# A change to a kernel

A Trainium2 kernel in Tile for eight cores. Each change is traced through the code before it is run; then its result is given, and at the end why.

## The inputs

From the reference program:

~~~python
kernel_name = 'mk_early_fusion_d1_tok_img768_r4_5a510f'
~~~

The reference program's inputs, by name, type and shape, before any split over the cores:

~~~text
x: bfloat16 [32, 3, 96, 96]
txt: bfloat16 [32, 77, 192]
L0_tok_offset_w: bfloat16 [512, 3, 16, 16]
L0_tok_offset_b: bfloat16 [512]
L0_tok_dconv_w: bfloat16 [192, 3, 16, 16]
L0_tok_bn_gamma: bfloat16 [192]
L0_tok_bn_beta: bfloat16 [192]
L0_attn_W_qkv: bfloat16 [192, 576]
L0_attn_b_qkv: bfloat16 [576]
L0_ffn_slots: bfloat16 [64, 192]
L0_ffn_scale: bfloat16 [64]
L0_ffn_fc1_weight: bfloat16 [64, 192, 768]
L0_ffn_fc1_bias: bfloat16 [64, 768]
L0_ffn_fc2_weight: bfloat16 [64, 768, 192]
L0_ffn_fc2_bias: bfloat16 [64, 192]
L0_ffn_norm_weight: bfloat16 [192]
~~~

## The kernel

This version passes the check below.

~~~python
import numpy as np
import ml_dtypes
import concourse.bass as bass
from concourse import mybir
BF = mybir.dt.bfloat16
F32 = mybir.dt.float32
ACT = mybir.ActivationFunctionType
ALU = mybir.AluOpType
AX = mybir.AxisListType
ENG = mybir.EngineType
GROUPS = [list(range(8))]
CORES = ("core_a", "core_b", "hbm")
NB = 4
R = 2
XP = 100
TXT = 77
IMG = 36
T = IMG + TXT
D = 192
EPS = 1e-5
LOGEXP = "natural_log_exp_and_others"
GELU = "gelu_and_others"
def input_shard_spec():
    return {
        "x": (CORES, None, None, None),
        "txt": (CORES, None, None),
        "L0_ffn_fc1_weight": (CORES, None, None),
        "L0_ffn_fc1_bias": (CORES, None),
        "L0_ffn_fc2_weight": (CORES, None, None),
        "L0_ffn_fc2_bias": (CORES, None),
    }
C_ID, C_MASK, C_SEL, C_NSEL, C_PERM = 0, 128, 128 + T, 128 + T + 96, 128 + T + 192
C_END = C_PERM + T + 1
def _constants():
    real = np.array([(i % 6) * 6 + i // 6 for i in range(IMG)] + list(range(IMG, T)))
    t, s = real[:, None], real[None, :]
    mask = np.where(s >= t, np.float32(0.99) ** np.maximum(s - t, 0).astype(np.float32), 0.0) / np.sqrt(np.float32(D))
    c = np.zeros((128, C_END), dtype=np.float32)
    c[:, :128] = np.eye(128)
    c[:T, C_MASK:C_MASK + T] = mask
    for b in range(NB):
        for ho in range(6):
            for q in range(4):
                c[b * 32 + ho * 4 + q, C_SEL + q * 24 + ho * 4 + b] = 1.0
    c[:, C_NSEL:C_NSEL + 96] = -c[:, C_SEL:C_SEL + 96]
    c[np.arange(T), C_PERM + real] = 1.0
    return c.astype(ml_dtypes.bfloat16)
def kernel(tc, ins, outs):
    nc = tc.nc
    V, S, P, G = nc.vector, nc.scalar, nc.tensor, nc.gpsimd
    out = outs[0]
    x, txt = ins["x"], ins["txt"]
    consts_d = nc.inline_tensor(_constants(), name="consts")
    with tc.tile_pool(name="sb", bufs=1) as sb, \
            tc.tile_pool(name="wk", bufs=4) as wk, \
            tc.tile_pool(name="ps", bufs=1, space=bass.MemoryType.PSUM) as ps, \
            tc.manual_schedule(engines={ENG.Activation, ENG.DVE, ENG.PE}):
        def bank(n=512, dt=F32, parts=128, name="t"):
            return ps.tile([parts, n], dt, name=name, tag="t", bufs=3)
        def one(tag, n=512, parts=128):
            return ps.tile([parts, n], F32, name=tag, tag=tag)
        cst = sb.tile([128, C_END], BF, name="cst")
        nc.scalar.dma_start(out=cst[:, 0:128], in_=consts_d[:, 0:128])
        ow = sb.tile([128, 4, 768], BF, name="ow")
        for i, eng in enumerate((nc.sync, nc.scalar)):
            eng.dma_start(out=ow[:, 2 * i:2 * i + 2, :],
                          in_=ins["L0_tok_offset_w"][i * 256:(i + 1) * 256].rearrange("(q o) c h w -> o q (c h w)", q=2))
        ident = cst[:, 0:128]
        mask = cst[:T, C_MASK:C_MASK + T]
        sel = cst[:, C_SEL:C_SEL + 96]
        nsel = cst[:, C_NSEL:C_NSEL + 96]
        perm = cst[:T, C_PERM:C_PERM + T + 1]
        zt = sb.tile([128, 512], BF, name="zt")
        G.memset(zt[:], 0.0)
        st = sb.tile([128, 3, 768], BF, name="st")
        V.memset(st[:], 0.0)
        for b in range(NB):
            eng = (nc.sync, nc.scalar)[b % 2]
            p0 = b * 32
            xb = x[b].rearrange("c h w -> c (h w)")
            src = bass.AP(tensor=xb.tensor, offset=xb[0:1, 2 * 96:2 * 96 + 1].offset, ap=[[384, 22], [9216, 3], [1, 768]])
            eng.dma_start(out=st[p0 + 1:p0 + 23], in_=src)
        xe = x.rearrange("b c h w -> b c (h w)")
        nc.sync.dma_start(out=st[0:128:32, :, 192:768], in_=xe[:, :, 0:576])
        nc.scalar.dma_start(out=st[23:128:32, :, 0:576], in_=xe[:, :, 90 * 96:96 * 96])
        owT = sb.tile([97, 8, 512], BF, name="owT")
        nc.sync.dma_start(out=cst[:, 128:], in_=consts_d[:, 128:])
        nc.sync.dma_start(out=owT[96:97, 0, :], in_=ins["L0_tok_offset_b"].rearrange("(a n) -> a n", a=1))
        dw = sb.tile([96, 2, 768], BF, name="dw")
        nc.sync.dma_start(out=dw[:], in_=ins["L0_tok_dconv_w"].rearrange("(h o) c y x -> o h (c y x)", h=2))
        txs = sb.tile([TXT, NB, D], BF, name="txs")
        nc.sync.dma_start(out=txs[:], in_=txt.rearrange("b t d -> t b d"))
        slots = sb.tile([64, D], BF, name="slots")
        nc.sync.dma_start(out=slots[:], in_=ins["L0_ffn_slots"][:, :])
        sscale = sb.tile([64, 1], BF, name="sscale")
        nc.sync.dma_start(out=sscale[:], in_=ins["L0_ffn_scale"].rearrange("(s a) -> s a", a=1))
        wq = sb.tile([97, 2, 576], BF, name="wq")
        nc.sync.dma_start(out=wq[:96], in_=ins["L0_attn_W_qkv"].rearrange("(h p) n -> p h n", h=2))
        nc.sync.dma_start(out=wq[96:97, 0, :], in_=ins["L0_attn_b_qkv"].rearrange("(a n) -> a n", a=1))
        htok = sb.tile([T, NB, D], BF, name="htok")
        nc.sync.dma_start(out=htok[IMG:T], in_=txt.rearrange("b t d -> t b d"))
        gb = sb.tile([96, 2, 2], BF, name="gb")
        nc.sync.dma_start(out=gb[:, 0, :], in_=ins["L0_tok_bn_gamma"].rearrange("(h p) -> p h", h=2))
        nc.sync.dma_start(out=gb[:, 1, :], in_=ins["L0_tok_bn_beta"].rearrange("(h p) -> p h", h=2))
        nw = sb.tile([T, D], BF, name="nw")
        nc.sync.dma_start(out=nw[:], in_=ins["L0_ffn_norm_weight"].rearrange("(a n) -> a n", a=1).to_broadcast([T, D]))
        b2 = sb.tile([8, D], BF, name="b2")
        nc.sync.dma_start(out=b2[:], in_=ins["L0_ffn_fc2_bias"][:, :])
        w1 = sb.tile([97, 8, 2, 768], BF, name="w1")
        w2 = sb.tile([128, 8, 6, D], BF, name="w2")
        nc.sync.dma_start(out=w1[96:97, :, 0, :], in_=ins["L0_ffn_fc1_bias"].rearrange("(a s) n -> a s n", a=1))
        for s in range(8):
            nc.sync.dma_start(out=w1[:96, s], in_=ins["L0_ffn_fc1_weight"][s].rearrange("(h p) o -> p h o", h=2))
        for s in range(8):
            nc.sync.dma_start(out=w2[:, s], in_=ins["L0_ffn_fc2_weight"][s].rearrange("(p j) o -> p j o", j=6))
        S.preload_act_table_set(LOGEXP)
        epsv = sb.tile([128, 8], F32, name="epsv")
        eps_at = {}
        def const(val):
            if val not in eps_at:
                eps_at[val] = len(eps_at)
                V.memset(epsv[:, eps_at[val]:eps_at[val] + 1], val)
            return eps_at[val]
        SQ = float(np.sqrt(192.0))
        for val in (0.0, -1.0, EPS, EPS * EPS / (1 + EPS), D * EPS, float(np.log(SQ))):
            const(val)
        def rsqrt(dst, src, eps, np_, gain=1.0):
            i, g = const(eps), const(0.0 if gain == 1.0 else float(np.log(gain)))
            S.activation(dst, src, ACT.Ln, bias=epsv[:np_, i:i + 1])
            S.activation(dst, dst, ACT.Exp, scale=-0.5, bias=epsv[:np_, g:g + 1])
        def keep_warm(n, cols=512, tag="sacc0"):
            w = one(tag)
            for _ in range(n):
                P.matmul(w[:, 0:cols], zt[:, 0:128], zt[:, 0:cols], start=True, stop=True, skip_group_check=True)
        ones = sb.tile([T, 128], BF, name="ones")
        V.memset(ones[:], 1.0)
        XD = sb.tile([128, 8, 3, XP], BF, name="XD")
        YD = sb.tile([128, 7, 3, XP], BF, name="YD")
        XY = sb.tile([128, 7, 3, XP], BF, name="XY")
        for t_ in (XD, YD):
            f = t_[:].rearrange("p r c w -> p (r c) w")
            V.memset(f[:, :, 0:R], 0.0)
            V.memset(f[:, :, R + 95:XP], 0.0)
        xT = sb.tile([97, 6, 2, 4, 24], BF, name="xT")
        G.memset(xT[96:97, :, 0, 0, :], 1.0)
        ofz = sb.tile([128, 4, 6, 128], BF, name="ofz")
        G.memset(ofz[:], 0.0)
        xh = sb.tile([97, 2, NB, T], BF, name="xh")
        G.memset(xh[96:97, 0], 1.0)
        yr = sb.tile([97, 8, 2, 8, NB], BF, name="yr")
        G.memset(yr[96:97, :, 0], 1.0)
        keep_warm(8)
        owr = sb.tile([128, 4, 768], BF, name="owr")
        pts = []
        for o in range(4):
            V.tensor_copy(owr[:, o].rearrange("o (y c x) -> o y c x", c=3, y=16),
                          ow[:, o].rearrange("o (c y x) -> o y c x", c=3, y=16))
        for o in range(4):
            pt = bank(1024, BF)
            for k in range(8):
                P.transpose(pt[:96, k * 128:(k + 1) * 128], owr[:, o, k * 96:(k + 1) * 96], ident)
            (V.tensor_copy if o % 2 else S.copy)(owT[:96, :, o * 128:(o + 1) * 128],
                                                 pt[:96, :].rearrange("p (k o) -> p k o", k=8))
        def spread(t4):
            return t4[:].rearrange("p w h (y c x) -> p (h y) c w x", y=2, c=3)
        def win(t, r0, c0):
            return t[:, r0:r0 + 4, :, c0:c0 + 96].rearrange("p y c (w x) -> p y c w x", w=6)
        sacc = [one("sacc%d" % i) for i in range(3)]
        def accumulate(pr, first, last, m):
            for wo in range(6):
                for kh in range(2):
                    slot = (wo % 2) * 2 + kh
                    P.matmul(sacc[wo // 2][:96, slot * 96:slot * 96 + 96], pr[:, wo, kh, :], m,
                             start=first and slot == 0, stop=last, skip_group_check=True)
        pr0 = sb.tile([128, 6, 2, 96], BF, name="pr0")
        str_ = st[:].rearrange("p c (r w x) -> p r c w x", r=8, w=6)
        stv = st[:].rearrange("p c (r w) -> p c r w", r=8)
        for k in range(4):
            V.tensor_copy(spread(pr0)[:, k], str_[:, R + k])
        accumulate(pr0, True, False, sel)
        V.tensor_sub(YD[:, :, :, R:R + 96].rearrange("p r c w -> p c r w"), stv[:, :, 1:8], stv[:, :, 0:7])
        for i in (1, 0, 2):
            (V.tensor_copy if i == 1 else S.copy)(
                xT[:96, 2 * i:2 * i + 2].rearrange("p a b c d -> p (a b c d)"), sacc[i][:96, 0:384])
        offp = [one("off0"), one("off1")]
        d = sb.tile([128, 2, 384], BF, name="d")
        for qo in range(4):
            pt = bank(144)
            k = 0
            for q in range(4):
                for kh in range(2):
                    kk = 97 if k == 0 else 96
                    P.matmul(pt[:], owT[:kk, k, qo * 128:(qo + 1) * 128], xT[:kk, :, kh, q, :],
                             start=k == 0, stop=k == 7)
                    k += 1
            if qo == 1:
                V.tensor_sub(XD[:, :, :, R:R + 95].rearrange("p r c w -> p c r w"), stv[:, :, :, 1:96], stv[:, :, :, 0:95])
            if qo == 3:
                V.tensor_copy(XD[:, :, :, R - 1:R].rearrange("p r c w -> p c r w"), stv[:, :, :, 0:1])
                V.tensor_scalar(XD[:, :, :, R + 95:R + 96].rearrange("p r c w -> p c r w"), stv[:, :, :, 95:96], -1.0, None, op0=ALU.mult)
            (V.tensor_copy if qo % 2 else S.copy)(
                ofz[:, qo].rearrange("p w (b h q) -> p w h b q", b=4, h=8)[:, :, 0:6, :, qo],
                pt[:].rearrange("p (w h b) -> p w h b", w=6, h=6))
        V.tensor_sub(XY[:, :, :, 0:XP - 1], XD[:, 1:8, :, 0:XP - 1], XD[:, 0:7, :, 0:XP - 1])
        for wo in range(6):
            for qo in range(4):
                P.matmul(offp[wo // 4][:, (wo % 4) * 128:(wo % 4 + 1) * 128], ofz[:, qo, wo, :], ident, start=qo == 0, stop=qo == 3)
        dv = d[:].rearrange("p y (k w j) -> p y k w j", k=4, w=6)
        for yx in range(2):
            S.copy(dv[:, yx, :, 0:4], offp[0][:, 0:512].rearrange("p (w k j y) -> p y k w j", w=4, k=4, j=16)[:, yx])
            V.tensor_copy(dv[:, yx, :, 4:6], offp[1][:, 0:256].rearrange("p (w k j y) -> p y k w j", w=2, k=4, j=16)[:, yx])
        rp = sb.tile([128, 4, 2, 384], BF, name="rp")
        V.tensor_scalar(rp[:, 0], d[:], 0.0, 1.0, op0=ALU.max, op1=ALU.min)
        V.tensor_scalar(rp[:, 1], d[:], 0.0, -1.0, op0=ALU.min, op1=ALU.max)
        m1 = const(-1.0)
        S.activation(rp[:, 2], d[:], ACT.Relu, bias=epsv[:, m1:m1 + 1])
        S.activation(rp[:, 3], d[:], ACT.Relu, scale=-1.0, bias=epsv[:, m1:m1 + 1])
        wT = sb.tile([96, 8, D], BF, name="wT")
        dwr = sb.tile([96, 2, 768], BF, name="dwr")
        qT = sb.tile([96, 2, NB, T], BF, name="qT")
        kT = sb.tile([96, 2, NB, T], BF, name="kT")
        s1 = sb.tile([TXT, 2, NB], F32, name="s1")
        v1 = sb.tile([TXT, NB], F32, name="v1")
        g1 = sb.tile([TXT, NB], F32, name="g1")
        n1 = sb.tile([TXT, NB], F32, name="n1")
        junk = sb.tile([T, D], BF, name="junk")
        xt1 = sb.tile([TXT, NB, D], BF, name="xt1")
        ssq = sb.tile([64, 1], F32, name="ssq")
        sj = sb.tile([64, D], BF, name="sj")
        sl = sb.tile([64, D], BF, name="sl")
        slT = sb.tile([96, 2, 64], BF, name="slT")
        b2a = sb.tile([128, 8], BF, name="b2a")
        b2b = sb.tile([64, 8], BF, name="b2b")
        nws = sb.tile([T, D], BF, name="nws")
        for h in range(2):
            S.copy(dwr[:, h].rearrange("o (y c x) -> o y c x", c=3, y=16),
                   dw[:, h].rearrange("o (c y x) -> o y c x", c=3, y=16))
        def conv_weights(k4):
            pt = bank(1024, BF)
            for k in range(4):
                for h in range(2):
                    P.transpose(pt[:96, k * 192 + h * 96:k * 192 + h * 96 + 96],
                                dwr[:, h, (k4 * 4 + k) * 96:(k4 * 4 + k + 1) * 96], ident[:96, :96])
            S.copy(wT[:, k4 * 4:k4 * 4 + 4].rearrange("p k o -> p (k o)"), pt[:96, :768])
        def text_stats():
            for b in range(NB):
                S.activation(junk[:TXT], txs[:, b], ACT.Square, accum_out=s1[:, 1, b:b + 1])
                S.activation(junk[:TXT], txs[:, b], ACT.Copy, accum_out=s1[:, 0, b:b + 1])
            S.activation(sj[:], slots[:], ACT.Square, accum_out=ssq[:])
            S.mul(nws[:], nw[:], float((1.0 + EPS) ** -0.5))
        def text_rstd():
            V.tensor_scalar(n1[:], s1[:, 0], -1.0 / D, None, op0=ALU.mult)
            V.tensor_mul(v1[:], n1[:], n1[:])
            V.scalar_tensor_tensor(v1[:], s1[:, 1], 1.0 / D, v1[:], op0=ALU.mult, op1=ALU.subtract)
            V.tensor_scalar(ssq[:], ssq[:], 1e-10, None, op0=ALU.max)
            rsqrt(g1[:], v1[:], EPS, TXT)
            rsqrt(ssq[:], ssq[:], 0.0, 64)
        def text_norm():
            V.tensor_mul(n1[:], n1[:], g1[:])
            V.tensor_mul(ssq[:], ssq[:], sscale[:])
            for b in range(NB):
                S.activation(xt1[:, b], txs[:, b], ACT.Identity, scale=g1[:, b:b + 1], bias=n1[:, b:b + 1])
            S.activation(sl[:], slots[:], ACT.Copy, scale=ssq[:])
        def text_transpose():
            pt = bank(1024, BF)
            for h in range(2):
                for b in range(NB):
                    o0 = (h * NB + b) * 78
                    P.transpose(pt[:96, o0:o0 + TXT], xt1[:, b, h * 96:(h + 1) * 96], ident[:TXT, :TXT])
            S.copy(xh[:96, :, :, IMG:T], pt[:96, 0:8 * 78].rearrange("p (h b t) -> p h b t", h=2, b=NB)[:, :, :, 0:TXT])
            pt = bank(1024, BF)
            for h in range(2):
                P.transpose(pt[:96, h * 64:h * 64 + 64], sl[:, h * 96:(h + 1) * 96], ident[:64, :64])
            P.transpose(pt[:, 128:136], b2[:, 0:128], ident[:8, :8])
            P.transpose(pt[:64, 136:144], b2[:, 128:192], ident[:8, :8])
            S.copy(slT[:].rearrange("p h s -> p (h s)"), pt[:96, 0:128])
            S.copy(b2a[:], pt[:, 128:136])
            S.copy(b2b[:], pt[:64, 136:144])
        def text_qk(which):
            dst = (qT, kT)[which]
            for h in range(2):
                pq = bank(NB * TXT, parts=96)
                for c in range(2):
                    kk = 97 - c
                    o0 = which * D + h * 96
                    P.matmul(pq[:], wq[:kk, c, o0:o0 + 96], xh[:kk, c, :, IMG:T], start=c == 0, stop=c == 1)
                S.copy(dst[:, h, :, IMG:T], pq[:].rearrange("p (b t) -> p b t", b=NB))
        gaps = {0: lambda: conv_weights(0), 1: lambda: conv_weights(1), 2: text_stats, 5: text_rstd, 6: text_norm,
                9: text_transpose, 11: lambda: text_qk(0), 13: lambda: text_qk(1)}
        shift = [0, -1, 1, -2]
        wgt = sb.tile([128, 4, 4, 384], BF, name="wgt")
        terms = []
        for j in range(4):
            terms.append((win(XD, R, R + shift[j]), rp[:, j, 1, :], None, j == 3))
            terms.append((win(YD, R + shift[j], R), rp[:, j, 0, :], None, j == 3))
        for i in range(4):
            for j in range(4):
                terms.append((win(XY, R + shift[i], R + shift[j]), wgt[:, i, j, :], i if j == 0 else None, (i == 3) != (j == 3)))
        pool_terms = {2, 7, 11, 15, 19}
        for n, (img, w, wi, neg) in enumerate(terms):
            if wi is not None:
                V.tensor_mul(wgt[:, wi], rp[:, :, 1, :], rp[:, wi, 0, :].unsqueeze(1).to_broadcast([128, 4, 384]))
            on_pool = n in pool_terms
            pr = wk.tile([128, 6, 2, 96], BF, name="prp" if on_pool else "pr")
            wb = w.rearrange("p (k w x) -> p k w x", k=4, w=6).unsqueeze(2).to_broadcast([128, 4, 3, 6, 16])
            (G if on_pool else V).tensor_mul(spread(pr), img, wb)
            terms[n] = (pr, neg)
            order = {2: [], 4: [4, 2], 7: [], 9: [9, 7], 11: [], 13: [13, 11], 15: [], 17: [17, 15], 19: [], 21: [21, 19]}.get(n, [n])
            for m in order:
                accumulate(terms[m][0], False, n == len(terms) - 1, nsel if terms[m][1] else sel)
            if n in gaps:
                gaps[n]()
        sT = sb.tile([96, 6, 2, 4, 24], BF, name="sT")
        for i in range(3):
            (V.tensor_copy if i == 1 else S.copy)(
                sT[:, 2 * i:2 * i + 2].rearrange("p a b c d -> p (a b c d)"), sacc[i][:96, 0:384])
        yp = bank(288, parts=96)
        for h in range(2):
            for k in range(8):
                P.matmul(yp[:, h * 144:(h + 1) * 144], wT[:, k, h * 96:(h + 1) * 96],
                         sT[:, :, k % 2, k // 2, :], start=k == 0, stop=k == 7)
        bst = sb.tile([96, 12], F32, name="bst")
        bsr = sb.tile([96, 8, 12], F32, name="bsr")
        for h in range(2):
            V.bn_stats(bst[:, h * 6:(h + 1) * 6], yp[:, h * 144:(h + 1) * 144])
        keep_warm(18, tag="sacc0")
        with tc.collective(replica_groups=GROUPS, shared_outs=[bsr[:]], sems=1) as cc:
            inc = cc.remote_dma_broadcast_einops(bsr[:], bst[:], remote_sem=cc.sems[0], repeat="R p f -> S p R f")
            cc.wait_inc(cc.sems[0], inc, acquire=[bsr[:]])
        mv = sb.tile([96, 2, 2], F32, name="mv")
        for h in range(2):
            V.bn_aggr(mv[:, h], bsr[:, :, h * 6:(h + 1) * 6])
        bsc = sb.tile([96, 2], F32, name="bsc")
        bbi = sb.tile([96, 2], F32, name="bbi")
        rsqrt(bsc[:], mv[:, :, 1], EPS, 96)
        S.preload_act_table_set(GELU)
        V.tensor_mul(bsc[:], bsc[:], gb[:, 0, :])
        V.tensor_mul(bbi[:], mv[:, :, 0], bsc[:])
        V.tensor_sub(bbi[:], gb[:, 1, :], bbi[:])
        hT = sb.tile([96, 2, NB, IMG], BF, name="hT")
        for h in range(2):
            S.activation(hT[:, h].rearrange("p b i -> p i b"), yp[:, h * 144:(h + 1) * 144].rearrange("p (i b) -> p i b", b=NB),
                         ACT.Gelu, bias=bbi[:, h:h + 1], scale=bsc[:, h:h + 1])
        S.preload_act_table_set(LOGEXP)
        NI = NB * IMG
        sm = bank(NI, parts=96)
        for h in range(2):
            P.matmul(sm[:], ones[:96, :96], hT[:, h], start=h == 0, stop=h == 1)
        keep_warm(3, tag="sacc1")
        xc = sb.tile([96, 2, NI], BF, name="xc")
        sq = sb.tile([96, 2, NI], BF, name="sq")
        for h in range(2):
            V.scalar_tensor_tensor(xc[:, h], sm[:], -1.0 / D, hT[:, h].rearrange("p b t -> p (b t)"), op0=ALU.mult, op1=ALU.add)
        V.tensor_mul(sq[:], xc[:], xc[:])
        vr = bank(NI, parts=96)
        for h in range(2):
            P.matmul(vr[:], ones[:96, :96], sq[:, h], start=h == 0, stop=h == 1)
        pt = bank(1024, BF)
        for b in range(NB):
            for h in range(2):
                P.transpose(pt[:IMG, b * D + h * 96:b * D + h * 96 + 96], hT[:, h, b, :], ident[:96, :96])
        keep_warm(2, tag="sacc1")
        rs = sb.tile([96, NI], F32, name="rs")
        rsqrt(rs[:], vr[:], D * EPS, 96, SQ)
        S.copy(htok[0:IMG].rearrange("p b d -> p (b d)"), pt[:IMG, 0:NB * D])
        for h in range(2):
            V.tensor_mul(xh[:96, h, :, 0:IMG], xc[:, h].rearrange("p (b t) -> p b t", b=NB),
                         rs[:].rearrange("p (b t) -> p b t", b=NB))
        for which, dst in ((0, qT), (1, kT)):
            pq = bank(2 * NI, parts=96)
            for h in range(2):
                for c in range(2):
                    kk = 97 - c
                    o0 = which * D + h * 96
                    P.matmul(pq[:, h * NI:(h + 1) * NI], wq[:kk, c, o0:o0 + 96], xh[:kk, c, :, 0:IMG], start=c == 0, stop=c == 1)
            (S.copy if which else V.tensor_copy)(dst[:, :, :, 0:IMG], pq[:].rearrange("p (h b t) -> p h b t", h=2, b=NB))
        pairs = ((0, 1), (2, 3))
        v = sb.tile([T, NB, D], BF, name="v")
        pp = sb.tile([T, NB, T], BF, name="pp")
        for pr2, bs in enumerate(pairs):
            pv = one("sacc%d" % (1 + pr2), 384, T)
            for i, b in enumerate(bs):
                for c in range(2):
                    kk = 97 - c
                    P.matmul(pv[:, i * D:(i + 1) * D], xh[:kk, c, b, :], wq[:kk, c, 384:576], start=c == 0, stop=c == 1)
            scp = bank(2 * T, parts=T)
            for i, b in enumerate(bs):
                for c in range(2):
                    P.matmul(scp[:, i * T:(i + 1) * T], kT[:, c, b, :], qT[:, c, b, :], start=c == 0, stop=c == 1)
            S.copy(v[:, bs[0]:bs[0] + 2].rearrange("p b d -> p (b d)"), pv[:])
            V.tensor_mul(pp[:, bs[0]:bs[0] + 2], scp[:].rearrange("p (b s) -> p b s", b=2),
                         mask.unsqueeze(1).to_broadcast([T, 2, T]))
        h2p = [one("off0", parts=T), one("off1", parts=T)]
        for pr2, bs in enumerate(pairs):
            for i, b in enumerate(bs):
                o = h2p[pr2][:, i * D:(i + 1) * D]
                P.matmul(o, ident[:T, :T], htok[:, b, :], start=True, stop=False)
                P.matmul(o, pp[:, b, :], v[:, b, :], start=False, stop=True)
        keep_warm(8, tag="sacc1")
        h2 = sb.tile([T, NB, D], BF, name="h2")
        st2 = sb.tile([T, NB, 6], F32, name="st2")
        mv2 = sb.tile([T, NB, 2], F32, name="mv2")
        g2 = sb.tile([T, NB], F32, name="g2")
        xn = sb.tile([T, NB, D], BF, name="xn")
        tok = sb.tile([T, NB, D], BF, name="tok")
        nrm = sb.tile([T, NB], F32, name="nrm")
        tokT = sb.tile([96, 2, NB, T], BF, name="tokT")
        def hp(b):
            return h2p[b // 2][:, (b % 2) * D:(b % 2 + 1) * D]
        for bs in pairs:
            for b in bs:
                V.bn_stats(st2[:, b], hp(b))
                V.bn_aggr(mv2[:, b], st2[:, b])
            rsqrt(g2[:, bs[0]:bs[0] + 2], mv2[:, bs[0]:bs[0] + 2, 1], EPS * EPS / (1 + EPS), T)
        for bs in pairs:
            for b in bs:
                V.tensor_scalar(xn[:, b], hp(b), mv2[:, b, 0:1], g2[:, b:b + 1], op0=ALU.subtract, op1=ALU.mult)
                V.tensor_mul(xn[:, b], xn[:, b], nws[:])
                S.activation(junk[:], xn[:, b], ACT.Square, accum_out=nrm[:, b:b + 1])
        lst = [bank(2 * T, parts=64) for _ in range(2)]
        lts = [one("sacc0", 256, T), one("sacc2", 256, T)]
        dm = sb.tile([64, NB], F32, name="dm")
        dg = sb.tile([64, NB, 64], BF, name="dg")
        for pr2, bs in enumerate(pairs):
            bb = slice(bs[0], bs[0] + 2)
            V.tensor_scalar(nrm[:, bb], nrm[:, bb], 1e-10, None, op0=ALU.max)
            rsqrt(nrm[:, bb], nrm[:, bb], 0.0, T)
            pt = bank(1024, BF)
            for i, b in enumerate(bs):
                V.tensor_scalar(tok[:, b], xn[:, b], nrm[:, b:b + 1], None, op0=ALU.mult)
                for h in range(2):
                    o0 = (h * 2 + i) * 114
                    P.transpose(pt[:96, o0:o0 + T], tok[:, b, h * 96:(h + 1) * 96], ident[:T, :T])
            S.copy(tokT[:, :, bb, :], pt[:96, 0:4 * 114].rearrange("p (h b t) -> p h b t", h=2, b=2)[:, :, :, 0:T])
            for c in range(2):
                P.matmul(lst[pr2][:], slT[:, c, :], tokT[:, c, bb, :], start=c == 0, stop=c == 1)
            for b in bs:
                for c in range(2):
                    P.matmul(lts[0][:, b * 64:(b + 1) * 64], tokT[:, c, b, :], slT[:, c, :], start=b == 0 and c == 0, stop=False,
                             skip_group_check=True)
            V.tensor_reduce(dm[:, bb], lst[pr2][:].rearrange("p (b t) -> p b t", b=2), axis=AX.X, op=ALU.max, negate=True)
            V.tensor_mul(dg[:, bb], ident[:64, :64].unsqueeze(1).to_broadcast([64, 2, 64]),
                         dm[:, bb].unsqueeze(2).to_broadcast([64, 2, 64]))
            for b in bs:
                P.matmul(lts[0][:, b * 64:(b + 1) * 64], ones[:64, :T], dg[:, b, :], start=False, stop=b == NB - 1,
                         skip_group_check=True)
            for b in bs:
                for c in range(2):
                    P.matmul(lts[1][:, b * 64:(b + 1) * 64], tokT[:, c, b, :], slT[:, c, :], start=c == 0, stop=c == 1)
        de = sb.tile([T, NB, 64], BF, name="de")
        S.activation(de[:].rearrange("p b s -> p (b s)"), lts[0][:], ACT.Exp)
        dsp = bank(256, parts=96)
        P.matmul(dsp[:], ones[:T, :96], de[:].rearrange("p b s -> p (b s)"), start=True, stop=True)
        yps = bank(512, parts=96)
        for h in range(2):
            for b in range(NB):
                o0 = (h * NB + b) * 64
                P.matmul(yps[:, o0:o0 + 64], xn[:, b, h * 96:(h + 1) * 96], de[:, b, :], start=True, stop=True)
        dsr = sb.tile([96, 256], F32, name="dsr")
        S.activation(dsr[:], dsp[:], ACT.Ln)
        S.activation(dsr[:], dsr[:], ACT.Exp, scale=-1.0)
        ys = sb.tile([96, 8, 2, 8, NB], BF, name="ys")
        for h in range(2):
            V.tensor_mul(ys[:, :, h].rearrange("p S s b -> p b S s"),
                         yps[:, h * 256:(h + 1) * 256].rearrange("p (b S s) -> p b S s", b=NB, S=8),
                         dsr[:].rearrange("p (b S s) -> p b S s", b=NB, S=8))
        with tc.collective(replica_groups=GROUPS, shared_outs=[yr[:]], sems=1) as cc:
            inc = cc.remote_dma_broadcast_einops(
                yr[:96].rearrange("p R h s b -> p R (h s b)"), ys[:].rearrange("p S h s b -> p S (h s b)"),
                remote_sem=cc.sems[0], rearrange="R p S f -> S p R f")
            cc.wait_inc(cc.sems[0], inc, acquire=[yr[:]])
        cm = sb.tile([T, NB], F32, name="cm")
        V.tensor_reduce(cm[:], lts[1][:].rearrange("p (b s) -> p b s", b=NB), axis=AX.X, op=ALU.max, negate=True)
        ce = sb.tile([T, NB, 64], BF, name="ce")
        cs = sb.tile([T, NB], F32, name="cs")
        cn = sb.tile([T, NB, 64], BF, name="cn")
        for b in range(NB):
            S.activation(ce[:, b], lts[1][:, b * 64:(b + 1) * 64], ACT.Exp, bias=cm[:, b:b + 1], accum_out=cs[:, b:b + 1])
        S.preload_act_table_set(GELU)
        V.reciprocal(cs[:], cs[:])
        V.tensor_mul(cn[:], ce[:], cs[:].unsqueeze(2).to_broadcast([T, NB, 64]))
        T1 = T + 1
        cT = sb.tile([64, NB, T1], BF, name="cT")
        pt = bank(512, parts=64)
        for b in range(NB):
            P.matmul(pt[:, b * T1:(b + 1) * T1], cn[:, b], perm, start=True, stop=True)
        V.tensor_copy(cT[:].rearrange("p b t -> p (b t)"), pt[:, 0:NB * T1])
        for i in range(2):
            V.tensor_copy(h2[:, 2 * i:2 * i + 2].rearrange("p b d -> p (b d)"), h2p[i][:, 0:384])
        keep_warm(4, tag="sacc1")
        hg = sb.tile([128, 8, 6, 32], BF, name="hg")
        for sp in range(4):
            f1 = one(("sacc0", "sacc1", "sacc2", "off0")[sp])
            for si in range(2):
                s = 2 * sp + si
                for j in range(6):
                    o0 = si * 192 + j * 32
                    for c in range(2):
                        kk = 97 - c
                        P.matmul(f1[:, o0:o0 + 32], w1[:kk, s, c].rearrange("p (m j) -> p j m", j=6)[:, j, :],
                                 yr[:kk, :, c, s, :], start=c == 0, stop=c == 1)
            S.activation(hg[:, 2 * sp:2 * sp + 2].rearrange("p s j b -> p (s j b)"), f1[:, 0:384], ACT.Gelu)
        cuts = ((0, 128), (128, 64))
        y2s = [sb.tile([n, 8, 8, NB], BF, name="y2s%d" % i) for i, (_, n) in enumerate(cuts)]
        y2r = [sb.tile([n, 8, 8, NB], BF, name="y2r%d" % i) for i, (_, n) in enumerate(cuts)]
        y2c = sb.tile([64, NB, D], BF, name="y2c")
        with tc.collective(replica_groups=GROUPS, shared_outs=[y2r[0][:], y2r[1][:]], sems=2) as cc:
            for i, (d0, n) in enumerate(cuts):
                y2p = bank(256, parts=n)
                for s in range(8):
                    for j in range(6):
                        P.matmul(y2p[:, s * 32:(s + 1) * 32], w2[:, s, j, d0:d0 + n], hg[:, s, j, :],
                                 start=j == 0, stop=j == 5)
                V.tensor_add(y2s[i][:].rearrange("p S s b -> p s S b"),
                             y2p[:].rearrange("p (s S b) -> p s S b", s=8, S=8),
                             (b2a, b2b)[i][:].unsqueeze(2).unsqueeze(3).to_broadcast([n, 8, 8, NB]))
                inc = cc.remote_dma_broadcast_einops(
                    y2r[i][:].rearrange("p R s b -> p R (s b)"), y2s[i][:].rearrange("p S s b -> p S (s b)"),
                    remote_sem=cc.sems[i], rearrange="R p S f -> S p R f")
            keep_warm(6, tag="sacc1")
            for i in range(2):
                cc.wait_inc(cc.sems[i], inc, acquire=[y2r[i][:]])
        for i, (d0, n) in enumerate(cuts):
            pt = bank(512, BF, parts=64)
            for b in range(NB):
                P.transpose(pt[:, b * n:(b + 1) * n], y2r[i][:, :, :, b].rearrange("p R s -> p (R s)"), ident[:n, :n])
            (S.copy if i else V.tensor_copy)(y2c[:, :, d0:d0 + n], pt[:, 0:NB * n].rearrange("p (b d) -> p b d", b=NB))
        U = T1 // 2
        ot = sb.tile([U, NB, 2, D], BF, name="ot")
        og = sb.tile([U, 2, 8, 2, 2 * D], BF, name="og")
        ov = out.rearrange("(r b) t d -> b t r d", r=8)
        with tc.collective(replica_groups=GROUPS, shared_outs=[og[:]], sems=2) as cc:
            for b in range(NB):
                fo = one(("sacc0", "sacc1", "sacc2", "off0")[b], parts=U)
                for k in range(2):
                    o = fo[:, k * D:(k + 1) * D]
                    P.matmul(o, cT[:, b, k:T1:2], y2c[:, b], start=True, stop=False)
                    P.matmul(o, perm[:, k:T1:2], h2[:, b, :], start=False, stop=True)
                (V.tensor_copy if b % 2 else S.copy)(ot[:, b].rearrange("p k d -> p (k d)"), fo[:, 0:2 * D])
                if b % 2:
                    inc = cc.remote_dma_broadcast_einops(og[:, b // 2].rearrange("p r b f -> p r (b f)"),
                                                         ot[:, b - 1:b + 1].rearrange("p b k d -> p (b k d)"),
                                                         remote_sem=cc.sems[b // 2], repeat="R p f -> S p R f")
            for i in range(2):
                cc.wait_inc(cc.sems[i], inc, acquire=[og[:, i]])
        for b in range(NB):
            src = bass.AP(tensor=out[:, :, :].tensor, offset=b * T * D,
                          ap=[[2 * D, U - 1], [NB * T * D, 8], [1, 2 * D]])
            (nc.sync, nc.scalar)[b % 2].dma_start(out=src, in_=og[0:U - 1, b // 2, :, b % 2, :])
        for i in range(2):
            (nc.sync, nc.scalar)[i].dma_start(
                out=out.rearrange("(r b) t d -> t r b d", r=8)[T - 1:T, :, 2 * i:2 * i + 2, :],
                in_=og[U - 1:U, i, :, :, 0:D])
~~~

## The check

Each version is built for the chip and then run in the instruction-level simulator with its race detector on. The run must end, and the outputs must be finite and agree with the reference within bounds. A version can fail by a data race, a semaphore race, a deadlock, NaN or inf, wrong values, a read of memory that it has not written, or a refusal by the build. The simulator fills memory that was never written with NaN and refuses most reads of bytes that still belong to an earlier tile. Tile gives a tile its slot at its first write; tiles of one tag take their slots in the order in which the code first writes them, while other ready work may be reordered; a deadlock over slots is found when the kernel is built. The race detector takes semaphore waits and drains, with what follows from them, as order. Queue order serves between TensorE's matmuls and transposes, except in the row-tile case below; on another engine it does not order a compute instruction's write after an earlier compute instruction's read, whatever the distance. It also counts as data races, when nothing orders them, two engines on one PSUM bank and 32-partition quadrant, reads included; two matmuls from different row tiles of one tiling mode into one bank and quadrant; and two Pool instructions in which different Q7 cores both read or both write the same 16 partitions, the cores being counted from each operand's start partition. A wait on an engine's compute instruction covers its earlier compute instructions. Most reads of SBUF or PSUM bytes last written under another tensor's name are refused, padding included.

## Change 1, to the kernel above

~~~diff
--- before.py
+++ after.py
@@ -4,6 +4,7 @@
 from concourse import mybir
 BF = mybir.dt.bfloat16
 F32 = mybir.dt.float32
+I32 = mybir.dt.int32
 ACT = mybir.ActivationFunctionType
 ALU = mybir.AluOpType
 AX = mybir.AxisListType
@@ -59,6 +60,7 @@
             return ps.tile([parts, n], dt, name=name, tag="t", bufs=3)
         def one(tag, n=512, parts=128):
             return ps.tile([parts, n], F32, name=tag, tag=tag)
+        S.preload_act_table_set(LOGEXP)
         cst = sb.tile([128, C_END], BF, name="cst")
         nc.scalar.dma_start(out=cst[:, 0:128], in_=consts_d[:, 0:128])
         ow = sb.tile([128, 4, 768], BF, name="ow")
@@ -75,14 +77,14 @@
         st = sb.tile([128, 3, 768], BF, name="st")
         V.memset(st[:], 0.0)
         for b in range(NB):
-            eng = (nc.sync, nc.scalar)[b % 2]
+            eng = (nc.sync, G)[b % 2]
             p0 = b * 32
             xb = x[b].rearrange("c h w -> c (h w)")
             src = bass.AP(tensor=xb.tensor, offset=xb[0:1, 2 * 96:2 * 96 + 1].offset, ap=[[384, 22], [9216, 3], [1, 768]])
             eng.dma_start(out=st[p0 + 1:p0 + 23], in_=src)
         xe = x.rearrange("b c h w -> b c (h w)")
         nc.sync.dma_start(out=st[0:128:32, :, 192:768], in_=xe[:, :, 0:576])
-        nc.scalar.dma_start(out=st[23:128:32, :, 0:576], in_=xe[:, :, 90 * 96:96 * 96])
+        G.dma_start(out=st[23:128:32, :, 0:576], in_=xe[:, :, 90 * 96:96 * 96])
         owT = sb.tile([97, 8, 512], BF, name="owT")
         nc.sync.dma_start(out=cst[:, 128:], in_=consts_d[:, 128:])
         nc.sync.dma_start(out=owT[96:97, 0, :], in_=ins["L0_tok_offset_b"].rearrange("(a n) -> a n", a=1))
@@ -113,7 +115,6 @@
             nc.sync.dma_start(out=w1[:96, s], in_=ins["L0_ffn_fc1_weight"][s].rearrange("(h p) o -> p h o", h=2))
         for s in range(8):
             nc.sync.dma_start(out=w2[:, s], in_=ins["L0_ffn_fc2_weight"][s].rearrange("(p j) o -> p j o", j=6))
-        S.preload_act_table_set(LOGEXP)
         epsv = sb.tile([128, 8], F32, name="epsv")
         eps_at = {}
         def const(val):
@@ -134,6 +135,8 @@
                 P.matmul(w[:, 0:cols], zt[:, 0:128], zt[:, 0:cols], start=True, stop=True, skip_group_check=True)
         ones = sb.tile([T, 128], BF, name="ones")
         V.memset(ones[:], 1.0)
+        onef = sb.tile([128, 1], F32, name="onef")
+        V.memset(onef[:], 1.0)
         XD = sb.tile([128, 8, 3, XP], BF, name="XD")
         YD = sb.tile([128, 7, 3, XP], BF, name="YD")
         XY = sb.tile([128, 7, 3, XP], BF, name="XY")
@@ -149,6 +152,76 @@
         G.memset(xh[96:97, 0], 1.0)
         yr = sb.tile([97, 8, 2, 8, NB], BF, name="yr")
         G.memset(yr[96:97, :, 0], 1.0)
+        wT = sb.tile([96, 8, D], BF, name="wT")
+        dwr = sb.tile([96, 2, 768], BF, name="dwr")
+        qT = sb.tile([96, 2, NB, T], BF, name="qT")
+        kT = sb.tile([96, 2, NB, T], BF, name="kT")
+        s1 = sb.tile([TXT, 2, NB], F32, name="s1")
+        v1 = sb.tile([TXT, NB], F32, name="v1")
+        g1 = sb.tile([TXT, NB], F32, name="g1")
+        n1 = sb.tile([TXT, NB], F32, name="n1")
+        junk = sb.tile([T, D], BF, name="junk")
+        xt1 = sb.tile([TXT, NB, D], BF, name="xt1")
+        ssq = sb.tile([64, 1], F32, name="ssq")
+        sj = sb.tile([64, D], BF, name="sj")
+        sl = sb.tile([64, D], BF, name="sl")
+        slT = sb.tile([96, 2, 64], BF, name="slT")
+        b2a = sb.tile([128, 8], BF, name="b2a")
+        b2b = sb.tile([64, 8], BF, name="b2b")
+        nws = sb.tile([T, D], BF, name="nws")
+        for h in range(2):
+            G.tensor_copy(dwr[:, h].rearrange("o (y c x) -> o y c x", c=3, y=16),
+                          dw[:, h].rearrange("o (c y x) -> o y c x", c=3, y=16))
+        def conv_weights(k4):
+            pt = bank(1024, BF)
+            for k in range(4):
+                for h in range(2):
+                    P.transpose(pt[:96, k * 192 + h * 96:k * 192 + h * 96 + 96],
+                                dwr[:, h, (k4 * 4 + k) * 96:(k4 * 4 + k + 1) * 96], ident[:96, :96])
+            S.copy(wT[:, k4 * 4:k4 * 4 + 4].rearrange("p k o -> p (k o)"), pt[:96, :768])
+        def text_stats(b):
+            S.activation(junk[:TXT], txs[:, b], ACT.Square, accum_out=s1[:, 1, b:b + 1])
+            S.activation(junk[:TXT], txs[:, b], ACT.Copy, accum_out=s1[:, 0, b:b + 1])
+        def text_var():
+            V.tensor_scalar(n1[:], s1[:, 0], -1.0 / D, None, op0=ALU.mult)
+            V.tensor_mul(v1[:], n1[:], n1[:])
+            V.scalar_tensor_tensor(v1[:], s1[:, 1], 1.0 / D, v1[:], op0=ALU.mult, op1=ALU.subtract)
+            V.tensor_scalar(ssq[:], ssq[:], 1e-10, None, op0=ALU.max)
+        def text_rstd():
+            rsqrt(g1[:], v1[:], EPS, TXT)
+            rsqrt(ssq[:], ssq[:], 0.0, 64)
+        def text_bias():
+            V.tensor_mul(n1[:], n1[:], g1[:])
+            V.tensor_mul(ssq[:], ssq[:], sscale[:])
+        def text_norm():
+            for b in range(NB):
+                S.activation(xt1[:, b], txs[:, b], ACT.Identity, scale=g1[:, b:b + 1], bias=n1[:, b:b + 1])
+            S.activation(sl[:], slots[:], ACT.Copy, scale=ssq[:])
+            S.mul(nws[:], nw[:], float((1.0 + EPS) ** -0.5))
+        def text_transpose():
+            pt = bank(1024, BF)
+            for h in range(2):
+                for b in range(NB):
+                    o0 = (h * NB + b) * 78
+                    P.transpose(pt[:96, o0:o0 + TXT], xt1[:, b, h * 96:(h + 1) * 96], ident[:TXT, :TXT])
+            S.copy(xh[:96, :, :, IMG:T], pt[:96, 0:8 * 78].rearrange("p (h b t) -> p h b t", h=2, b=NB)[:, :, :, 0:TXT])
+            pt = bank(1024, BF)
+            for h in range(2):
+                P.transpose(pt[:96, h * 64:h * 64 + 64], sl[:, h * 96:(h + 1) * 96], ident[:64, :64])
+            P.transpose(pt[:, 128:136], b2[:, 0:128], ident[:8, :8])
+            P.transpose(pt[:64, 136:144], b2[:, 128:192], ident[:8, :8])
+            S.copy(slT[:].rearrange("p h s -> p (h s)"), pt[:96, 0:128])
+            S.copy(b2a[:], pt[:, 128:136])
+            S.copy(b2b[:], pt[:64, 136:144])
+        def text_qk(which):
+            dst = (qT, kT)[which]
+            for h in range(2):
+                pq = bank(NB * TXT, parts=96)
+                for c in range(2):
+                    kk = 97 - c
+                    o0 = which * D + h * 96
+                    P.matmul(pq[:], wq[:kk, c, o0:o0 + 96], xh[:kk, c, :, IMG:T], start=c == 0, stop=c == 1)
+                S.copy(dst[:, h, :, IMG:T], pq[:].rearrange("p (b t) -> p b t", b=NB))
         keep_warm(8)
         owr = sb.tile([128, 4, 768], BF, name="owr")
         pts = []
@@ -182,6 +255,8 @@
         for i in (1, 0, 2):
             (V.tensor_copy if i == 1 else S.copy)(
                 xT[:96, 2 * i:2 * i + 2].rearrange("p a b c d -> p (a b c d)"), sacc[i][:96, 0:384])
+        text_stats(0)
+        text_stats(1)
         offp = [one("off0"), one("off1")]
         d = sb.tile([128, 2, 384], BF, name="d")
         for qo in range(4):
@@ -201,7 +276,13 @@
             (V.tensor_copy if qo % 2 else S.copy)(
                 ofz[:, qo].rearrange("p w (b h q) -> p w h b q", b=4, h=8)[:, :, 0:6, :, qo],
                 pt[:].rearrange("p (w h b) -> p w h b", w=6, h=6))
+            if qo == 0:
+                text_stats(2)
+                S.activation(sj[:], slots[:], ACT.Square, accum_out=ssq[:])
+            if qo == 2:
+                text_stats(3)
         V.tensor_sub(XY[:, :, :, 0:XP - 1], XD[:, 1:8, :, 0:XP - 1], XD[:, 0:7, :, 0:XP - 1])
+        text_var()
         for wo in range(6):
             for qo in range(4):
                 P.matmul(offp[wo // 4][:, (wo % 4) * 128:(wo % 4 + 1) * 128], ofz[:, qo, wo, :], ident, start=qo == 0, stop=qo == 3)
@@ -215,101 +296,69 @@
         m1 = const(-1.0)
         S.activation(rp[:, 2], d[:], ACT.Relu, bias=epsv[:, m1:m1 + 1])
         S.activation(rp[:, 3], d[:], ACT.Relu, scale=-1.0, bias=epsv[:, m1:m1 + 1])
-        wT = sb.tile([96, 8, D], BF, name="wT")
-        dwr = sb.tile([96, 2, 768], BF, name="dwr")
-        qT = sb.tile([96, 2, NB, T], BF, name="qT")
-        kT = sb.tile([96, 2, NB, T], BF, name="kT")
-        s1 = sb.tile([TXT, 2, NB], F32, name="s1")
-        v1 = sb.tile([TXT, NB], F32, name="v1")
-        g1 = sb.tile([TXT, NB], F32, name="g1")
-        n1 = sb.tile([TXT, NB], F32, name="n1")
-        junk = sb.tile([T, D], BF, name="junk")
-        xt1 = sb.tile([TXT, NB, D], BF, name="xt1")
-        ssq = sb.tile([64, 1], F32, name="ssq")
-        sj = sb.tile([64, D], BF, name="sj")
-        sl = sb.tile([64, D], BF, name="sl")
-        slT = sb.tile([96, 2, 64], BF, name="slT")
-        b2a = sb.tile([128, 8], BF, name="b2a")
-        b2b = sb.tile([64, 8], BF, name="b2b")
-        nws = sb.tile([T, D], BF, name="nws")
-        for h in range(2):
-            S.copy(dwr[:, h].rearrange("o (y c x) -> o y c x", c=3, y=16),
-                   dw[:, h].rearrange("o (c y x) -> o y c x", c=3, y=16))
-        def conv_weights(k4):
-            pt = bank(1024, BF)
-            for k in range(4):
-                for h in range(2):
-                    P.transpose(pt[:96, k * 192 + h * 96:k * 192 + h * 96 + 96],
-                                dwr[:, h, (k4 * 4 + k) * 96:(k4 * 4 + k + 1) * 96], ident[:96, :96])
-            S.copy(wT[:, k4 * 4:k4 * 4 + 4].rearrange("p k o -> p (k o)"), pt[:96, :768])
-        def text_stats():
-            for b in range(NB):
-                S.activation(junk[:TXT], txs[:, b], ACT.Square, accum_out=s1[:, 1, b:b + 1])
-                S.activation(junk[:TXT], txs[:, b], ACT.Copy, accum_out=s1[:, 0, b:b + 1])
-            S.activation(sj[:], slots[:], ACT.Square, accum_out=ssq[:])
-            S.mul(nws[:], nw[:], float((1.0 + EPS) ** -0.5))
-        def text_rstd():
-            V.tensor_scalar(n1[:], s1[:, 0], -1.0 / D, None, op0=ALU.mult)
-            V.tensor_mul(v1[:], n1[:], n1[:])
-            V.scalar_tensor_tensor(v1[:], s1[:, 1], 1.0 / D, v1[:], op0=ALU.mult, op1=ALU.subtract)
-            V.tensor_scalar(ssq[:], ssq[:], 1e-10, None, op0=ALU.max)
-            rsqrt(g1[:], v1[:], EPS, TXT)
-            rsqrt(ssq[:], ssq[:], 0.0, 64)
-        def text_norm():
-            V.tensor_mul(n1[:], n1[:], g1[:])
-            V.tensor_mul(ssq[:], ssq[:], sscale[:])
-            for b in range(NB):
-                S.activation(xt1[:, b], txs[:, b], ACT.Identity, scale=g1[:, b:b + 1], bias=n1[:, b:b + 1])
-            S.activation(sl[:], slots[:], ACT.Copy, scale=ssq[:])
-        def text_transpose():
-            pt = bank(1024, BF)
-            for h in range(2):
-                for b in range(NB):
-                    o0 = (h * NB + b) * 78
-                    P.transpose(pt[:96, o0:o0 + TXT], xt1[:, b, h * 96:(h + 1) * 96], ident[:TXT, :TXT])
-            S.copy(xh[:96, :, :, IMG:T], pt[:96, 0:8 * 78].rearrange("p (h b t) -> p h b t", h=2, b=NB)[:, :, :, 0:TXT])
-            pt = bank(1024, BF)
-            for h in range(2):
-                P.transpose(pt[:96, h * 64:h * 64 + 64], sl[:, h * 96:(h + 1) * 96], ident[:64, :64])
-            P.transpose(pt[:, 128:136], b2[:, 0:128], ident[:8, :8])
-            P.transpose(pt[:64, 136:144], b2[:, 128:192], ident[:8, :8])
-            S.copy(slT[:].rearrange("p h s -> p (h s)"), pt[:96, 0:128])
-            S.copy(b2a[:], pt[:, 128:136])
-            S.copy(b2b[:], pt[:64, 136:144])
-        def text_qk(which):
-            dst = (qT, kT)[which]
-            for h in range(2):
-                pq = bank(NB * TXT, parts=96)
-                for c in range(2):
-                    kk = 97 - c
-                    o0 = which * D + h * 96
-                    P.matmul(pq[:], wq[:kk, c, o0:o0 + 96], xh[:kk, c, :, IMG:T], start=c == 0, stop=c == 1)
-                S.copy(dst[:, h, :, IMG:T], pq[:].rearrange("p (b t) -> p b t", b=NB))
-        gaps = {0: lambda: conv_weights(0), 1: lambda: conv_weights(1), 2: text_stats, 5: text_rstd, 6: text_norm,
-                9: text_transpose, 11: lambda: text_qk(0), 13: lambda: text_qk(1)}
+        text_rstd()
+        far = sb.tile([128, 2], F32, name="far")
+        both = sb.tile([128, 2, 384], BF, name="both")
+        bjunk = sb.tile([128, 2, 384], BF, name="bjunk")
+        def far_flags():
+            V.tensor_add(both[:], rp[:, 2], rp[:, 3])
+            S.activation(bjunk[:], both[:], ACT.Relu, bias=epsv[:, m1:m1 + 1], accum_out=far[:, 1:2])
+            V.tensor_mul(both[:, 0], both[:, 0], both[:, 1])
+            S.activation(bjunk[:, 0], both[:, 0], ACT.Copy, accum_out=far[:, 0:1])
+        fs = sb.tile([1, 2], F32, name="fs")
+        fi = sb.tile([1, 1], I32, name="fi")
+        def far_level():
+            pt = bank(2, parts=1)
+            P.matmul(pt[:], onef[:], far[:], start=True, stop=True)
+            V.tensor_scalar(fs[:], pt[:], 0.0, None, op0=ALU.is_gt)
+            V.scalar_tensor_tensor(fi[:], fs[:, 1:2], 2.0, fs[:, 0:1], op0=ALU.mult, op1=ALU.add)
+        gaps = {0: lambda: conv_weights(0), 1: lambda: (conv_weights(1), text_bias(), text_norm()), 3: far_flags,
+                5: text_transpose, 7: lambda: text_qk(0), 9: lambda: text_qk(1), 11: far_level}
         shift = [0, -1, 1, -2]
         wgt = sb.tile([128, 4, 4, 384], BF, name="wgt")
-        terms = []
-        for j in range(4):
-            terms.append((win(XD, R, R + shift[j]), rp[:, j, 1, :], None, j == 3))
-            terms.append((win(YD, R + shift[j], R), rp[:, j, 0, :], None, j == 3))
-        for i in range(4):
-            for j in range(4):
-                terms.append((win(XY, R + shift[i], R + shift[j]), wgt[:, i, j, :], i if j == 0 else None, (i == 3) != (j == 3)))
-        pool_terms = {2, 7, 11, 15, 19}
-        for n, (img, w, wi, neg) in enumerate(terms):
-            if wi is not None:
-                V.tensor_mul(wgt[:, wi], rp[:, :, 1, :], rp[:, wi, 0, :].unsqueeze(1).to_broadcast([128, 4, 384]))
-            on_pool = n in pool_terms
-            pr = wk.tile([128, 6, 2, 96], BF, name="prp" if on_pool else "pr")
+        def cross(i, j):
+            return win(XY, R + shift[i], R + shift[j]), wgt[:, i, j, :], (i == 3) != (j == 3)
+        def weights(i, j0, j1):
+            V.tensor_mul(wgt[:, i, j0:j1], rp[:, j0:j1, 1, :], rp[:, i, 0, :].unsqueeze(1).to_broadcast([128, j1 - j0, 384]))
+        def product(eng, term, name):
+            img, w, neg = term
+            pr = wk.tile([128, 6, 2, 96], BF, name=name, bufs=3 if eng is G else 4)
             wb = w.rearrange("p (k w x) -> p k w x", k=4, w=6).unsqueeze(2).to_broadcast([128, 4, 3, 6, 16])
-            (G if on_pool else V).tensor_mul(spread(pr), img, wb)
-            terms[n] = (pr, neg)
-            order = {2: [], 4: [4, 2], 7: [], 9: [9, 7], 11: [], 13: [13, 11], 15: [], 17: [17, 15], 19: [], 21: [21, 19]}.get(n, [n])
-            for m in order:
-                accumulate(terms[m][0], False, n == len(terms) - 1, nsel if terms[m][1] else sel)
+            eng.tensor_mul(spread(pr), img, wb)
+            return pr, nsel if neg else sel
+        xs_ = [(win(XD, R, R + shift[j]), rp[:, j, 1, :], j == 3) for j in range(4)]
+        ys_ = [(win(YD, R + shift[j], R), rp[:, j, 0, :], j == 3) for j in range(4)]
+        on_pool = [ys_[1], ys_[2], ys_[3], cross(1, 2), cross(2, 1)]
+        on_vec = [xs_[0], xs_[1], ys_[0], (0, 0, 4), cross(0, 0), cross(0, 1), xs_[2], xs_[3], cross(0, 2), cross(0, 3),
+                  (1, 0, 4), (2, 0, 2), cross(1, 0), cross(1, 1), cross(1, 3), (3, 0, 2), cross(2, 0), cross(3, 0), cross(3, 1)]
+        tv, tp, n = 0.0, 0.4, 0
+        pooled = []
+        for item in on_pool:
+            tp += 2.45
+            pooled.append((tp, item))
+        made = []
+        for item in on_vec:
+            if len(item) == 3 and isinstance(item[0], int):
+                weights(*item)
+                tv += 0.95
+                continue
+            tv += 0.72
+            made.append(product(V, item, "pr"))
+            accumulate(made[-1][0], False, False, made[-1][1])
             if n in gaps:
                 gaps[n]()
+            n += 1
+            while pooled and (pooled[0][0] <= tv or n == 15):
+                pr, m = product(G, pooled.pop(0)[1], "prp")
+                accumulate(pr, False, False, m)
+        level = nc.values_load(fi[0:1, 0:1], min_val=0, max_val=3)
+        with tc.If(level > 0):
+            for i in (2, 3):
+                weights(i, 2, 4)
+            for i in (2, 3):
+                for j in (2, 3):
+                    pr, m = product(V, cross(i, j), "pr")
+                    accumulate(pr, False, i == 3 and j == 3, m)
         sT = sb.tile([96, 6, 2, 4, 24], BF, name="sT")
         for i in range(3):
             (V.tensor_copy if i == 1 else S.copy)(
@@ -323,7 +372,7 @@
         bsr = sb.tile([96, 8, 12], F32, name="bsr")
         for h in range(2):
             V.bn_stats(bst[:, h * 6:(h + 1) * 6], yp[:, h * 144:(h + 1) * 144])
-        keep_warm(18, tag="sacc0")
+        keep_warm(12, tag="sacc0")
         with tc.collective(replica_groups=GROUPS, shared_outs=[bsr[:]], sems=1) as cc:
             inc = cc.remote_dma_broadcast_einops(bsr[:], bst[:], remote_sem=cc.sems[0], repeat="R p f -> S p R f")
             cc.wait_inc(cc.sems[0], inc, acquire=[bsr[:]])
@@ -517,7 +566,12 @@
                 inc = cc.remote_dma_broadcast_einops(
                     y2r[i][:].rearrange("p R s b -> p R (s b)"), y2s[i][:].rearrange("p S s b -> p S (s b)"),
                     remote_sem=cc.sems[i], rearrange="R p S f -> S p R f")
-            keep_warm(6, tag="sacc1")
+            U = T1 // 2
+            fos = [one(t_, parts=U) for t_ in ("sacc0", "sacc1", "sacc2", "off0")]
+            for b in range(NB):
+                for k in range(2):
+                    P.matmul(fos[b][:, k * D:(k + 1) * D], perm[:, k:T1:2], h2[:, b, :], start=k == 0, stop=False,
+                             skip_group_check=True)
             for i in range(2):
                 cc.wait_inc(cc.sems[i], inc, acquire=[y2r[i][:]])
         for i, (d0, n) in enumerate(cuts):
@@ -525,17 +579,15 @@
             for b in range(NB):
                 P.transpose(pt[:, b * n:(b + 1) * n], y2r[i][:, :, :, b].rearrange("p R s -> p (R s)"), ident[:n, :n])
             (S.copy if i else V.tensor_copy)(y2c[:, :, d0:d0 + n], pt[:, 0:NB * n].rearrange("p (b d) -> p b d", b=NB))
-        U = T1 // 2
         ot = sb.tile([U, NB, 2, D], BF, name="ot")
         og = sb.tile([U, 2, 8, 2, 2 * D], BF, name="og")
         ov = out.rearrange("(r b) t d -> b t r d", r=8)
         with tc.collective(replica_groups=GROUPS, shared_outs=[og[:]], sems=2) as cc:
             for b in range(NB):
-                fo = one(("sacc0", "sacc1", "sacc2", "off0")[b], parts=U)
+                fo = fos[b]
                 for k in range(2):
-                    o = fo[:, k * D:(k + 1) * D]
-                    P.matmul(o, cT[:, b, k:T1:2], y2c[:, b], start=True, stop=False)
-                    P.matmul(o, perm[:, k:T1:2], h2[:, b, :], start=False, stop=True)
+                    P.matmul(fo[:, k * D:(k + 1) * D], cT[:, b, k:T1:2], y2c[:, b], start=False, stop=k == 1,
+                             skip_group_check=True)
                 (V.tensor_copy if b % 2 else S.copy)(ot[:, b].rearrange("p k d -> p (k d)"), fo[:, 0:2 * D])
                 if b % 2:
                     inc = cc.remote_dma_broadcast_einops(og[:, b // 2].rearrange("p r b f -> p r (b f)"),
~~~

### Trace

1. The hunks, in order.
 - `I32` is added, for tile `fi`.
 - `S.preload_act_table_set(LOGEXP)` moves to the front of the Activation queue.
 - Half of the `st` loads, and the `st[23:128:32]` load, go from `nc.scalar` to `G`.
 - `onef` [128,1] F32 is added.
 - The text tiles and functions move up. `dwr` is now filled by `G.tensor_copy`. Statistics are split per batch and called between the `sacc` copies and the `ofz` copies.
 - `far`, `both`, `bjunk`, `fs` and `fi` are added, with `far_flags` and `far_level`.
 - The term loop becomes `on_vec` / `on_pool` with `prp` at 3 slots. Four cross terms go under `tc.If(level > 0)`.
 - `keep_warm` drops from 18 to 12.
 - The final `h2` matmuls move before the wait, into `fos` on `sacc0`, `sacc1`, `sacc2`, `off0`. A `keep_warm(6)` on `sacc1` goes.

2. Loads of `st`. `V.memset(st[:], 0.0)` is traced first, so the Pool DMAs depend on it through the tile. Batch 1 writes partitions 33–54. The last load writes 23, 55, 87, 119, and the sync load writes 0, 32, 64, 96, so no bytes are shared. The Trainium skill's DMA page lets GpSimd issue plain loads. Dim 0 carries the partitions. Nothing is wrong here.

3. Table preload. Up to `Gelu` the functions are Copy, Square, Identity, Relu, Ln and Exp. They ran under LOGEXP before, and the next set change is unchanged. Closed.

4. Text work. `s1[:,0/1,b]` is filled for b=0,1 after the `xT` copies, b=2 at qo=0 and b=3 at qo=2. `ssq` is written at qo=0. `text_var` follows and reads all four columns and `ssq`. `text_rstd` then needs `v1` and `ssq`, and its constants EPS and 0.0 are in the preset list. `text_bias` and `text_norm` run at gap 1, in that order. `text_transpose` at gap 5 reads `xt1`, `sl` and `b2`, all written. `nws` is written in `text_norm`, long before its read. `wq` and `txs` loads were traced earlier. Every read has an earlier writer.

5. `dwr` on Pool: `dw` and `dwr` are both SBUF, 96 partitions from 0, bf16. Core k serves the same partitions in both operands, and the copies for h=0 and h=1 write different columns. Its readers are PE transposes, which Tile orders. Legal.

6. Do the terms cover the old set? The 4 `xs_` are on Vector; `ys_[0]` is on Vector and `ys_[1..3]` on Pool. Cross terms: 00, 01, 02, 03, 10, 11, 13, 20, 30, 31 on Vector, 12 and 21 on Pool, and 22, 23, 32, 33 in the If. That is 16 cross terms. Signs use `(i == 3) != (j == 3)` as before.

7. Is a Pool product traced before its weights? The `tp` values are 2.85, 5.30, 7.75, 10.20, 12.65. `tv` reaches 0.72, 1.44, 2.16, then 3.11 with `weights(0,0,4)`, and 3.83 at c00, where `ys_[1]` is emitted. At xs_[3] `tv` is 5.99, so `ys_[2]` is emitted. c03 brings 7.43, and `weights(1,0,4)` and `weights(2,0,2)` bring 9.33. c10 gives 10.05, emitting `ys_[3]`; c11 gives 10.77, emitting cross(1,2) with `wgt[:,1]` already written. c13 is 11.49 and `weights(3,0,2)` 12.44. c20 is 13.16, emitting cross(2,1), whose `wgt[:,2,1]` is written. The list is empty before n reaches 15. The suspicion closes.

8. Gaps. There are 15 Vector products, n=0..14, so keys 0, 1, 3, 5, 7, 9, 11 all fire. Each product is accumulated at once, so the 4 `pr` and 3 `prp` slots always have a PE reader traced before reuse. No slot cycle arises.

9. Is the If condition a superset of the need? `rp[:,2]` is relu(d-1) and `rp[:,3]` is relu(-d-1). `both` is their sum, nonzero where |d|>1. `far[:,0]` sums y times x of it; `far[:,1]` sums relu(both-1). The four deferred weights are products of one y part and one x part of these, so they vanish when `far[:,0]` is zero. `far[:,1]` only adds cases. bf16 underflow could drop only negligible terms. Padded partitions have `ofz` zero, hence d=0. All terms are nonnegative, so nothing cancels. Values hold either way.

10. `both` is overwritten in place by `V.tensor_mul(both[:, 0], both[:, 0], both[:, 1])` after an Activation read of all of it. Tile tracks that write after read. `bjunk` is rewritten by the same engine as output only. `far` columns 0 and 1 are both written before the matmul.

11. `far_level`: `onef` and `far` are F32, K=128, M=1, N=2, giving `pt` [1,2] in a `t` bank. `is_gt` gives 0 or 1 in `fs`; `fi` is 2*fs1+fs0, in 0..3, agreeing with `max_val=3`. The Vector output is int32 in SBUF, with one PSUM input in the first op and none in the second. Small integers are exact. `nc.values_load` reads `fi` after its write, which Tile orders.

12. The If. It writes `wgt[:,2:4,2:4]`, which nobody else writes, makes four `pr` tiles for the 4 slots, and accumulates into `sacc` with start False. The bits there are set, so the matmuls add. When it is skipped, no matmul on `sacc` has stop set. The PSUM page says `last_mm` has no effect on trn2, and `skip_group_check=True` is on each matmul. Already `lts[0]` sets stop only for its last batch. Reads by `sT` come after the block. How the builder joins semaphores over an If inside `manual_schedule` is not printed; Tile documents the If as a discrete unit and owns the semaphores. Residual doubt remains, but no printed line fails.

13. Cores may differ in `level`. No collective lies in the block, and later collective waits only wait longer. No hang.

14. `fos`: T1=114, U=57. For each b, k=0 has start True and clears the bits of the bank over partitions 0–63, writing columns 0–191. k=1, start False, finds columns 192–383 clear and overwrites. Later `cT[:, b, k:T1:2]` with start False adds to both halves. There is one start per bank, so the clearing of the other half does not hurt. This is the first idiom of the PSUM page.

15. Could the early first write deadlock? `sacc0`, `sacc1`, `sacc2`, `off0` last held `f1`, released after the Gelu activations into `hg`. The `y2p` matmuls before `fos` already need `hg`. `h2` was copied out of `off0` before `f1` took it. No later tile of these four tags is allocated. The removed `keep_warm(6)` had no readers. PSUM stays 3+3+2 = 8 banks.

16. `keep_warm(12)` takes `sacc0` after the `sT` copies, as 18 did; the count carries no wait. SBUF grows by `both` and `bjunk`, 3 KiB in all, less one 2304-byte `prp` slot, so space is not in question.

17. Weighing: no fault was found. The riskiest access is the read of `sacc` after a possibly skipped block; it closes because all accumulations outside it precede in the trace and the skipped terms are zero. Next is the two-half accumulation in `fos`, closed by `start=k == 0`. The forecast is a pass, with the remaining doubt on the If and the register load.

Verdict before the run: it passes the check (chance of passing: 77 in 100).

### Result

The version was refused by the build.

~~~text
ValueError: Not enough space for pool "wk" with 15.75 kb per partition, max_allocated=0 in MemoryType.SB. There was 15.25 kb per partition left
Pool allocated at kernel.py:69
~~~

## Trying a fix

The message gives pool `wk` a need of 15.75 kb and 15.25 kb left, a shortfall of 0.5 kb. Four `pr` and three `prp` slots of 6*2*96 bf16 are 7*2304 = 16128 bytes, the 15.75. Dropping a `prp` slot saved 2304 bytes, but `both` and `bjunk` added 1536 each in `sb`, besides the small tiles; step 16 compared sizes without knowing the room. A repair must free at least 512 bytes per partition. `bjunk` only receives results that nobody reads. `d` has its shape and dtype, and its last use is `S.activation(rp[:, 3], d[:]`, traced before `far_flags`. Discarding into `d` frees 1536 bytes and keeps the flags, the branch and all seven slots; a smaller slot count would change the pipelining instead.

~~~diff
--- before.py
+++ after.py
@@ -300,10 +300,9 @@
         far = sb.tile([128, 2], F32, name="far")
         both = sb.tile([128, 2, 384], BF, name="both")
-        bjunk = sb.tile([128, 2, 384], BF, name="bjunk")
         def far_flags():
             V.tensor_add(both[:], rp[:, 2], rp[:, 3])
-            S.activation(bjunk[:], both[:], ACT.Relu, bias=epsv[:, m1:m1 + 1], accum_out=far[:, 1:2])
+            S.activation(d[:], both[:], ACT.Relu, bias=epsv[:, m1:m1 + 1], accum_out=far[:, 1:2])
             V.tensor_mul(both[:, 0], both[:, 0], both[:, 1])
-            S.activation(bjunk[:, 0], both[:, 0], ACT.Copy, accum_out=far[:, 0:1])
+            S.activation(d[:, 0], both[:, 0], ACT.Copy, accum_out=far[:, 0:1])
         fs = sb.tile([1, 2], F32, name="fs")
         fi = sb.tile([1, 1], I32, name="fi")
~~~

Without `bjunk` about 16.75 kb remain for the 15.75 kb of `wk`. The new writes into `d` must follow the four reads that fill `rp`; those are traced earlier, and Tile orders a write after a read. No later line reads `d`. The remaining risk is a second fault behind the allocation refusal, above all in the register load and the If under the manual schedule, neither of which has yet run. Chance of passing: 77 in 100.

The patched version passed the check.

The run confirms that 1536 freed bytes suffice and that the register load and the If, which no earlier run had reached, pass the check; the patched version was not run on a chip. The patch cures the shortage and gives up no slot and no part of the change. It adds one tracked order, the discards after the reads of `d`. Removing a `prp` slot is another place to mend, not proven here.

## Why change 1 failed

The rule is that all pools open together must fit the usable SBUF, about 208 KiB per partition by the Trainium skill's SBUF page; the build enforces it. Before the change the eight product slots needed 18432 B. With the four small tiles padded to 32 B each, `sb` then took 3200 B less, which left 384 B spare. Only that margin protected these lines.

On a chip. The build refuses this version, so no program exists and nothing reaches a chip.

The trace in hindsight. Step 16 went wrong: "SBUF grows by `both` and `bjunk`, 3 KiB in all, less one 2304-byte `prp` slot, so space is not in question." It found a net growth of 768 B, left out `onef`, `far`, `fs` and `fi`, and assumed free room without totalling the pools.

The `sb` pool is opened with `bufs=1`, so each of its tiles takes one slot. Rounded up to 32 B, they sum to 197216 B, led by `w1` and `og` at 24576 each, `w2` at 18432 and `wgt` at 12288. Of 208 KiB, 212992 B, that leaves 15776 B, already below what seven slots need. The message's figure is 160 B lower still.

Step 8 counted the same slots, "4 `pr` and 3 `prp`", for a cycle only and not in bytes. The emission times of step 7 recount correctly. Step 17 inherits the slip: it weighs reads and accumulations and finds no fault. The patched version differs only in `bjunk` and the two lines that wrote it, and the If and register load that step 17 doubted passed with it.

To carry over. When a change adds or enlarges tiles or raises a slot count in any SBUF pool, add up the bytes per partition of every slot of all pools open together against about 208 KiB; a tile on one partition counts as well. A net growth under 1 KiB can still be the part that does not fit.
